# A change to a kernel

A Trainium2 kernel in raw Bass. Each change is traced through the code before it is run; then its result is given, and at the end why.

## The reference

~~~python
import numpy as np
import jax
import jax.numpy as jnp
def _softmax(x, axis=-1):
    return jax.nn.softmax(x, axis=axis)
def _gelu(x):
    return jax.nn.gelu(x, approximate=True)
def _silu(x):
    return jax.nn.silu(x)
def _sigmoid(x):
    return jax.nn.sigmoid(x)
def _layernorm(x, axis=-1, eps=1e-05):
    m = jnp.mean(x, axis=axis, keepdims=True)
    v = jnp.var(x, axis=axis, keepdims=True)
    return (x - m) / jnp.sqrt(v + eps)
def _scatter_add(tgt, idx, src, axis=0):
    return tgt.at[idx].add(src)
def _segment_sum(src, seg, n):
    return jax.ops.segment_sum(src, seg, n)
kernel_name = 'mk_macaron_d1_jaxref_r4_0aabdf'
def setup_inputs(seed: int=0):
    np.random.seed(seed)
    _w = jnp.asarray
    def _L0_attn_setup():
        import jax, jax.numpy as jnp
        import numpy as np
        import math
        D_MODEL = 512
        NUM_HEADS = 16
        HEAD_DIM = D_MODEL // NUM_HEADS
        key = jax.random.key(seed)
        k_x, k_wqkv, k_bqkv, k_wo, k_bo = jax.random.split(key, 5)
        B, S = (2, 512)
        scale = 1.0 / math.sqrt(D_MODEL)
        return {'x': jax.random.normal(k_x, (B, S, D_MODEL), dtype=jnp.float32), 'w_qkv': jax.random.normal(k_wqkv, (3 * D_MODEL, D_MODEL), dtype=jnp.float32) * scale, 'b_qkv': jax.random.normal(k_bqkv, (3 * D_MODEL,), dtype=jnp.float32) * 0.01, 'w_out': jax.random.normal(k_wo, (D_MODEL, D_MODEL), dtype=jnp.float32) * scale, 'b_out': jax.random.normal(k_bo, (D_MODEL,), dtype=jnp.float32) * 0.01}
    _L0_attn_in = _L0_attn_setup()
    def _L0_ffn_setup():
        import jax, jax.numpy as jnp
        import numpy as np
        BLOCK_SIZE = 32
        HIDDEN_SIZE = 512
        MLP_DIM = 4096
        NVFP4_LUT = jnp.array([0.0, 0.5, 1.0, 1.5, 2.0, 3.0, 4.0, 6.0, 0.0, -0.5, -1.0, -1.5, -2.0, -3.0, -4.0, -6.0], dtype=jnp.float32)
        def dequant_nvfp4(W_packed, scales, block=BLOCK_SIZE):
            N = W_packed.shape[0]
            low = W_packed & 15
            high = W_packed >> 4 & 15
            idx = jnp.stack([low, high], axis=-1).reshape(N, -1)
            vals = NVFP4_LUT[idx]
            K = vals.shape[1]
            vals = vals.reshape(N, K // block, block) * scales[:, :, None]
            return vals.reshape(N, K)
        key = jax.random.key(seed)
        ks = jax.random.split(key, 7)
        x = jax.random.normal(ks[0], (4, 32, HIDDEN_SIZE), dtype=jnp.float32)
        gate_W_packed = jax.random.randint(ks[1], (MLP_DIM, HIDDEN_SIZE // 2), 0, 64, dtype=jnp.int32)
        gate_scales = jax.random.uniform(ks[2], (MLP_DIM, HIDDEN_SIZE // BLOCK_SIZE), dtype=jnp.float32) * 0.1 + 0.001
        up_W_packed = jax.random.randint(ks[3], (MLP_DIM, HIDDEN_SIZE // 2), 0, 64, dtype=jnp.int32)
        up_scales = jax.random.uniform(ks[4], (MLP_DIM, HIDDEN_SIZE // BLOCK_SIZE), dtype=jnp.float32) * 0.1 + 0.001
        down_W_packed = jax.random.randint(ks[5], (HIDDEN_SIZE, MLP_DIM // 2), 0, 64, dtype=jnp.int32)
        down_scales = jax.random.uniform(ks[6], (HIDDEN_SIZE, MLP_DIM // BLOCK_SIZE), dtype=jnp.float32) * 0.1 + 0.001
        return {'x': x, 'gate_W_packed': gate_W_packed, 'gate_scales': gate_scales, 'up_W_packed': up_W_packed, 'up_scales': up_scales, 'down_W_packed': down_W_packed, 'down_scales': down_scales}
    _L0_ffn_in = _L0_ffn_setup()
    _d = {'L0_attn_x': _L0_attn_in['x'], 'L0_attn_w_qkv': _L0_attn_in['w_qkv'], 'L0_attn_b_qkv': _L0_attn_in['b_qkv'], 'L0_attn_w_out': _L0_attn_in['w_out'], 'L0_attn_b_out': _L0_attn_in['b_out'], 'L0_ffn_gate_W_packed': _L0_ffn_in['gate_W_packed'], 'L0_ffn_gate_scales': _L0_ffn_in['gate_scales'], 'L0_ffn_up_W_packed': _L0_ffn_in['up_W_packed'], 'L0_ffn_up_scales': _L0_ffn_in['up_scales'], 'L0_ffn_down_W_packed': _L0_ffn_in['down_W_packed'], 'L0_ffn_down_scales': _L0_ffn_in['down_scales']}
    _x0 = _d['L0_attn_x']
    _d['L0_attn_x'] = jax.random.normal(jax.random.fold_in(jax.random.key(seed), 1), (1, 2048, 512), dtype=_x0.dtype)
    del _x0
    return _d
def reference(L0_attn_x, L0_attn_w_qkv, L0_attn_b_qkv, L0_attn_w_out, L0_attn_b_out, L0_ffn_gate_W_packed, L0_ffn_gate_scales, L0_ffn_up_W_packed, L0_ffn_up_scales, L0_ffn_down_W_packed, L0_ffn_down_scales):
    def _L0_attn_ref(x, w_qkv, b_qkv, w_out, b_out):
        import jax, jax.numpy as jnp
        import numpy as np
        import math
        D_MODEL = 512
        NUM_HEADS = 16
        HEAD_DIM = D_MODEL // NUM_HEADS
        B, S, D = x.shape
        H, Hd = (NUM_HEADS, HEAD_DIM)
        qkv = jnp.einsum('bsd,ed->bse', x, w_qkv) + b_qkv
        qkv = qkv.reshape(B, S, 3, H, Hd)
        q = jnp.transpose(qkv[:, :, 0], (0, 2, 1, 3))
        k = jnp.transpose(qkv[:, :, 1], (0, 2, 1, 3))
        v = jnp.transpose(qkv[:, :, 2], (0, 2, 1, 3))
        scores = jnp.einsum('bhqd,bhkd->bhqk', q, k) / math.sqrt(Hd)
        causal = jnp.triu(jnp.full((S, S), -jnp.inf, dtype=scores.dtype), k=1)
        scores = scores + causal[None, None]
        attn = jax.nn.softmax(scores, axis=-1)
        out = jnp.einsum('bhqk,bhkd->bhqd', attn, v)
        out = jnp.transpose(out, (0, 2, 1, 3)).reshape(B, S, D)
        return jnp.einsum('bsd,ed->bse', out, w_out) + b_out
    def _L0_ffn_ref(x, gate_W_packed, gate_scales, up_W_packed, up_scales, down_W_packed, down_scales):
        import jax, jax.numpy as jnp
        import numpy as np
        BLOCK_SIZE = 32
        HIDDEN_SIZE = 512
        MLP_DIM = 4096
        NVFP4_LUT = jnp.array([0.0, 0.5, 1.0, 1.5, 2.0, 3.0, 4.0, 6.0, 0.0, -0.5, -1.0, -1.5, -2.0, -3.0, -4.0, -6.0], dtype=jnp.float32)
        def dequant_nvfp4(W_packed, scales, block=BLOCK_SIZE):
            N = W_packed.shape[0]
            low = W_packed & 15
            high = W_packed >> 4 & 15
            idx = jnp.stack([low, high], axis=-1).reshape(N, -1)
            vals = NVFP4_LUT[idx]
            K = vals.shape[1]
            vals = vals.reshape(N, K // block, block) * scales[:, :, None]
            return vals.reshape(N, K)
        B, S, H = x.shape
        xt = x.reshape(B * S, H)
        Wg = dequant_nvfp4(gate_W_packed, gate_scales)
        Wu = dequant_nvfp4(up_W_packed, up_scales)
        Wd = dequant_nvfp4(down_W_packed, down_scales)
        gate = jnp.einsum('th,nh->tn', xt, Wg)
        up = jnp.einsum('th,nh->tn', xt, Wu)
        gelu = jnp.tanh(0.7978845608028654 * (gate + 0.044715 * gate ** 3)) * gate * 0.5 + gate * 0.5
        inter = gelu * up
        out = jnp.einsum('tn,hn->th', inter, Wd)
        return out.reshape(B, S, H)
    x = L0_attn_x
    x = x + 0.5 * _L0_ffn_ref(_layernorm(x, axis=-1), L0_ffn_gate_W_packed, L0_ffn_gate_scales, L0_ffn_up_W_packed, L0_ffn_up_scales, L0_ffn_down_W_packed, L0_ffn_down_scales)
    x = x + _L0_attn_ref(_layernorm(x, axis=-1), L0_attn_w_qkv, L0_attn_b_qkv, L0_attn_w_out, L0_attn_b_out)
    x = x + 0.5 * _L0_ffn_ref(_layernorm(x, axis=-1), L0_ffn_gate_W_packed, L0_ffn_gate_scales, L0_ffn_up_W_packed, L0_ffn_up_scales, L0_ffn_down_W_packed, L0_ffn_down_scales)
    return x
_drawn_inputs = setup_inputs
def setup_inputs(seed=0):
    import zlib
    import numpy as np
    out = dict(_drawn_inputs(seed))
    spreads = {}
    factors = {'L0_attn_w_qkv': 8.0, 'L0_attn_b_qkv': 8.0, 'L0_attn_w_out': 8.0, 'L0_attn_b_out': 200.0}
    for name, (base, spread) in spreads.items():
        noise = np.random.default_rng([zlib.crc32(name.encode()), seed]).standard_normal(out[name].shape)
        drawn = base * np.exp(spread * noise) if base else spread * noise
        out[name] = jnp.asarray(drawn.astype(out[name].dtype))
    for name, factor in factors.items():
        out[name] = (out[name] * factor).astype(out[name].dtype)
    return out
~~~

## The kernel

This version passes the check below. Parts that the changes do not touch are left out, as marked.

~~~python
from contextlib import ExitStack
import concourse.bass as bass
from concourse import mybir
ALU = mybir.AluOpType
ACT = mybir.ActivationFunctionType
AX = mybir.AxisListType
F32 = mybir.dt.float32
F32R = mybir.dt.float32r
F16 = mybir.dt.float16
BF16 = mybir.dt.bfloat16
I32 = mybir.dt.int32
P = 128
TOKENS = 2048
D = 512
KT = D // P
TB = 512
# ... lines 17 to 25 left out
HEADS = 16
HD = D // HEADS
# ... lines 28 to 36 left out
MASKED = -1e30
def f32(ap):
    return ap.bitcast(F32)
def cols(i, n):
    return slice(i * n, (i + 1) * n)
def split_products(pe, out, w_high, w_low, x_high, x_low, first, last):
    pe.matmul(out, w_high, x_high, start=first, stop=False, skip_group_check=True)
    pe.matmul(out, w_high, x_low, start=False, stop=False, skip_group_check=True)
    return pe.matmul(out, w_low, x_high, start=False, stop=last, skip_group_check=True)
class Norm:
    def __init__(self, nc, ctx, tag, x, x_high, x_low, centred, squares, pairs, std, averager, eps,
                 mean_bank, var_bank, x_loaded):
        def sem(name):
            return ctx.enter_context(nc.semaphore(f"{tag}_{name}"))
# ... lines 51 to 55 left out
        self.constants_ready = sem("constants_ready")
# ... lines 57 to 67 left out
    def sum_pairs(self, engine, tb):
# ... lines 69 to 72 left out
        engine.tensor_tensor(self.pairs, self.x[:, 0:2, cols(tb, TB)], self.x[:, 2:4, cols(tb, TB)],
                             ALU.add).then_inc(self.pairs_ready, 1)
    def mean(self, pe, tb):
        if tb == 0:
            pe.wait_ge(self.constants_ready, 2)
# ... lines 78 to 80 left out
        for k in range(2):
            last = pe.matmul(self.mean_bank[tb % 2], self.averager[:], self.pairs[:, k, :],
                             start=(k == 0), stop=(k == 1))
        last.then_inc(self.mean_ready, 1)
    def centre(self, dve, tb):
# ... lines 86 to 88 left out
        dve.tensor_tensor(self.centred[tb % 2], self.x[:, :, cols(tb, TB)],
                          self.mean_bank[tb % 2].unsqueeze(1).broadcast_to([P, KT, TB]),
                          ALU.subtract).then_inc(self.centred_ready, 1)
    def square(self, act, tb):
# ... lines 93 to 98 left out
    def sum_square_pairs(self, dve, tb):
        dve.wait_ge(self.squares_ready, KT * (tb + 1))
        dve.tensor_tensor(self.squares[:, 0:2, :], self.squares[:, 0:2, :], self.squares[:, 2:4, :],
                          ALU.add).then_inc(self.square_pairs_ready, 1)
    def variance(self, pe, tb):
# ... lines 104 to 106 left out
        for k in range(2):
            last = pe.matmul(self.var_bank[tb % 2], self.averager[:], self.squares[:, k, :],
                             start=(k == 0), stop=(k == 1))
        last.then_inc(self.variance_ready, 1)
# ... lines 111 to 122 left out
    def high(self, act, tb):
        for k in range(KT):
            act.wait_ge(self.normed_ready, KT * tb + k + 1)
            act.activation(self.x_high[:, k, cols(tb, TB)], self.centred[tb % 2][:, k, :], ACT.Copy)\
               .then_inc(self.high_ready, 1)
    def low(self, pool, tb):
        for k in range(KT):
            pool.wait_ge(self.high_ready, KT * tb + k + 1)
            pool.tensor_tensor(self.x_low[:, k, cols(tb, TB)], self.centred[tb % 2][:, k, :],
                               f32(self.x_high[:, k, cols(tb, TB)]), ALU.subtract).then_inc(self.low_ready, 1)
def ffn(nc, tag, x, bank, packed, scales, x_in, x_out):
    with ExitStack() as ctx:
        def sb(name, shape, dtype):
            return ctx.enter_context(nc.sbuf_tensor(f"{tag}_{name}", shape, dtype))
        def sem(name):
            return ctx.enter_context(nc.semaphore(f"{tag}_{name}"))
# ... lines 139 to 144 left out
        with ExitStack() as overlaid:
            def norm_sb(name, shape):
                return overlaid.enter_context(nc.sbuf_tensor(f"{tag}_{name}", shape, F32))
# ... lines 148 to 162 left out
        square = [gelu[:, n, :] for n in range(2)]
# ... lines 164 to 187 left out
        def _(sp):
# ... lines 189 to 193 left out
            if x_in is not None:
                sp.dma_start(x[:, :, cols(0, TB)], x_in[:, :, cols(0, TB)]).then_inc(x_loaded[0], 16)
            for piece in range(NPIECE):
                load_words(0, piece)
            if x_in is not None:
                for tb in range(1, NTB):
                    sp.dma_start(x[:, :, cols(tb, TB)], x_in[:, :, cols(tb, TB)]).then_inc(x_loaded[tb], 16)
            with sp.Fori(1, NGROUP) as g:
# ... lines 202 to 204 left out
            if x_out is not None:
                for tb in range(NTB):
                    for k in range(KT):
                        st = NTB * (NGROUP - 1) + tb
                        sp.wait_ge(down_free, KT * st + KT + k + 1)
                        sp.dma_start(x_out[:, k, cols(tb, TB)], x[:, k, cols(tb, TB)]).then_inc(stored, 16)
                sp.wait_ge(stored, 16 * NTB * KT)
        @block.tensor
        def _(pe):
            def gate_up_tile(gg, s, tb, m, first=False, norm=False):
                if not first:
                    pe.wait_ge(product_ready, 16 * gg + (8 * s + 2 * tb + m - 1))
                for out, piece in ((gate_bank[m], GATE), (up_bank[m], UP)):
                    if m == 0 and tb == 0:
                        pe.wait_ge(w_low_ready, 6 * gg + (3 * s + piece + 1))
                    for k in range(KT):
                        if norm and m == 0 and piece == GATE:
                            pe.wait_ge(n.low_ready, KT * tb + k + 1)
                        c, b = divmod(k, 2)
                        w = slice(c * GROUP + m * P, c * GROUP + (m + 1) * P)
                        last = split_products(
                            pe, out, w_high[s][:, b, piece, w], w_low[s][:, b, piece, w],
                            x_high[:, k, cols(tb, TB)], x_low[:, k, cols(tb, TB)],
                            k == 0, k == KT - 1)
                last.then_inc(gate_up_ready, 1)
# ... lines 230 to 232 left out
            def down(gg, s, tb):
# ... lines 234 to 236 left out
                for k in range(KT):
                    pe.wait_ge(down_free, 32 * gg + (16 * s + 4 * tb + k + 1))
                    for m in range(2):
                        last = split_products(
                            pe, down_bank[k], w_high[s][:, m, DOWN, cols(k, P)],
                            w_low[s][:, m, DOWN, cols(k, P)],
                            inner[:, tb % 2, m, 0, :], inner[:, tb % 2, m, 1, :], m == 0, m == 1)
                    last.then_inc(down_ready, 1)
# ... lines 245 to 272 left out
            with pe.Fori(1, NGROUP // 2 - 1) as gg:
# ... lines 274 to 278 left out
        def _(dve):
# ... lines 280 to 302 left out
            def gelu_tiles(gg, s, tb, tiles=range(2), first=False):
                for m in tiles:
                    i = 8 * s + 2 * tb + m
                    dve.wait_ge(square_ready, 16 * gg + (i + 1))
                    dve.scalar_tensor_tensor(out=cubic[m], in0=square[m], scalar=1.0 / GELU_A,
                                             in1=gate_bank[m], op0=ALU.add, op1=ALU.mult)\
                       .then_inc(cubic_ready, 1)
                    dve.wait_ge(tanh_ready, 16 * gg + (i + 1))
                    dve.scalar_tensor_tensor(out=cubic[m], in0=square[m], scalar=1.0,
                                             in1=gate_bank[m], op0=ALU.add, op1=ALU.mult)\
# ... lines 313 to 318 left out
            def add_down(gg, s, tb):
                for k in range(KT):
                    dve.wait_ge(down_ready, 32 * gg + (16 * s + 4 * tb + k + 1))
                    dve.scalar_tensor_tensor(out=x[:, k, cols(tb, TB)], in0=down_bank[k],
                                             scalar=FFN_BACK, in1=x[:, k, cols(tb, TB)],
                                             op0=ALU.mult, op1=ALU.add).then_inc(down_free, 1)
# ... lines 325 to 333 left out
            dve.memset(averager[:], 1.0 / D).then_inc(n.constants_ready, 1)
            dve.memset(eps[:], EPS).then_inc(n.constants_ready, 1)
# ... lines 336 to 367 left out
            with dve.Fori(1, NGROUP // 2 - 1) as gg:
# ... lines 369 to 373 left out
        def _(act):
# ... lines 375 to 379 left out
            def gelu_tiles(gg, s, tb, tiles=range(2), after_down=None):
                for m in tiles:
                    i = 8 * s + 2 * tb + m
                    act.wait_ge(gate_up_ready, 16 * gg + (i + 1))
                    act.activation(square[m], gate_bank[m], ACT.Square, scale=CODE).then_inc(square_ready, 1)
                    act.wait_ge(cubic_ready, 16 * gg + (i + 1))
                    act.activation(square[m], cubic[m], ACT.Tanh, scale=GELU_C * GELU_A * CODE)\
# ... lines 387 to 399 left out
            act.wait_ge(n.constants_ready, 2)
            weight_high(0, 0, GATE)
            n.square(act, 0)
            weight_high(0, 0, UP)
            n.standard_deviation(act, 0)
            n.square(act, 1)
# ... lines 406 to 409 left out
            n.square(act, 2)
            gelu_tiles(0, 0, 0)
            n.standard_deviation(act, 2)
            n.square(act, 3)
# ... lines 414 to 425 left out
            with act.Fori(1, NGROUP // 2 - 1) as gg:
# ... lines 427 to 431 left out
        def _(pool):
# ... lines 433 to 470 left out
            with pool.Fori(1, NGROUP // 2 - 1) as gg:
# ... lines 472 to 475 left out
def tiles_of_block(b):
# ... lines 477 to 479 left out
    spread = [kt for j in range(4) for kt in (2 * j, 2 * j + 1, diagonal[j])]
    return spread + list(range(8, 4 * b))
LANES = [[(b, kt) for b in lane for kt in tiles_of_block(b)] for lane in ((3, 0), (2, 1))]
TILES = [tile for pair in zip(*LANES) for tile in pair]
BLOCKS = (3, 2, 1, 0)
RANK = {b: BLOCKS.index(b) for b in BLOCKS}
CHUNKS = [(b, qt, c) for b in BLOCKS for qt in range(4 * b, 4 * b + 4) for c in range(b + 1)]
SLOTS = len(TILES)
FIRST_OF_BLOCK = [[tile[0] for tile in TILES].index(b) for b in BLOCKS]
LAST_OF_BLOCK = [max(t for t in range(SLOTS) if TILES[t][0] == b) for b in BLOCKS]
LAST_CHUNK = {b: max(m for m in range(SLOTS) if CHUNKS[m][0] == b) for b in BLOCKS}
BANKS = [(3, 2), (0, 1)]
BANK_OF = {b: e for e, pair in enumerate(BANKS) for b in pair}
BANK_DONE = [max(t for t in range(SLOTS) if BANK_OF[TILES[t][0]] == e) for e in range(2)]
SCORE_BANKS = 3
# ... lines 495 to 500 stand in the diff
MAXED_AT = {[t for t in range(SLOTS) if LAST_CHUNK[b] in chunks_of_slot(t)][0]: b for b in BLOCKS}
ROWS_AT = {t + ROWS_AFTER: b for t, b in MAXED_AT.items()}
ITEMS = [item for t in range(SLOTS)
         for item in [("chunk", m) for m in chunks_of_slot(t)] + ([("rows", ROWS_AT[t])] if t in ROWS_AT else [])]
MAX_BANKS = 3
DIAGONAL = [m for m in range(SLOTS) if CHUNKS[m][2] == CHUNKS[m][0]]
def max_bank_of(s, item):
    return (len(ITEMS) * s + ITEMS.index(item)) % MAX_BANKS
class Heads:
    STACK = 3 * HD
    ROWS = STACK + 2
    LOAD = 7 * 16
    def __init__(self, nc, ctx, max_bank, qk_parts, v_parts):
        def sb(name, shape, dtype):
            return ctx.enter_context(nc.sbuf_tensor(name, shape, dtype))
        def sem(name):
            return ctx.enter_context(nc.semaphore(name))
        self.queries, self.keys, self.values = [], [], []
        with ExitStack() as overlaid:
            self.norm_centred = overlaid.enter_context(nc.sbuf_tensor("qkv_centred", [P, 2, KT, TB], F32))
            self.norm_pairs = overlaid.enter_context(nc.sbuf_tensor("qkv_pairs", [P, 2, TB], F32))
        self.add_slot(nc, ctx)
        self.max_bank, self.qk_parts, self.v_parts = max_bank, qk_parts, v_parts
        self.chunk_max = sb("chunk_max", [P, 2, 4, NTB], F32)
        self.minus_max = sb("minus_max", [P, 2, 4], F32)
# ... lines 526 to 537 stand in the diff
            self.wv_low = overlaid.enter_context(nc.sbuf_tensor("wv_low", [P, KT, D], F32R))
        self.add_slot(nc, ctx)
        self.filled = sem("filled")
        self.constants_ready = sem("heads_constants_ready")
        self.loaded = [sem(f"head_loaded{i}") for i in range(3)]
        self.max_scores_ready = sem("max_scores_ready")
        self.max_taken = sem("max_taken")
        self.max_steps = sem("max_steps")
        self.max_parts_ready = sem("max_parts_ready")
        self.rows_in_bank = sem("rows_in_bank")
        self.rows_ready = sem("rows_ready")
    def add_slot(self, nc, ctx):
        i = len(self.queries)
        self.queries.append(ctx.enter_context(nc.sbuf_tensor(f"queries{i}", [self.ROWS, TOKENS], F32R)))
        self.keys.append(ctx.enter_context(nc.sbuf_tensor(f"keys{i}", [self.ROWS, TOKENS], F32R)))
        self.values.append(ctx.enter_context(nc.sbuf_tensor(f"values{i}", [P, TT, VCOLS], F32)))
        ctx.enter_context(nc.sbuf_tensor(f"values_pad{i}", [P, TT, HD], F32))
    def fill_ones(self, engine, i):
        engine.memset(f32(self.keys[i][self.STACK:self.ROWS, :]), 1.0).then_inc(self.constants_ready, 1)
        engine.memset(self.values[i][:, :, HD:VCOLS], 1.0).then_inc(self.constants_ready, 1)
    def load(self, sp, h, i):
        for part, row in ((0, 0), (1, HD), (0, 2 * HD)):
            sp.dma_start(f32(self.queries[i][row:row + HD, :]),
                         self.qk_parts[part, bass.ds(h * HD, HD), :]).then_inc(self.loaded[i], 16)
        for part, row in ((0, 0), (0, HD), (1, 2 * HD)):
            sp.dma_start(f32(self.keys[i][row:row + HD, :]),
# ... lines 564 to 566 left out
    def wait_for_max_bank(self, pe, hp, s, item):
        before = len(ITEMS) * s + ITEMS.index(item) - MAX_BANKS
# ... lines 569 to 571 left out
        if kind == "chunk":
            pe.wait_ge(self.max_taken, 120 * hp + (SLOTS * s + j + 1))
        else:
            pe.wait_ge(self.rows_ready, 12 * hp + (NTB * s + RANK[j] + 1))
    def max_chunk(self, pe, hp, s, m):
# ... lines 577 to 581 left out
        width = TB if c < b else (qt % 4 + 1) * P
        out = self.max_bank[max_bank_of(s, ("chunk", m))]
        last = pe.matmul(out[:, 0:width], self.queries[i][0:self.STACK, cols(qt, P)],
                         self.keys[i][0:self.STACK, c * TB:c * TB + width], start=True, stop=True,
                         skip_group_check=True)
        last.then_inc(self.max_scores_ready, 1)
    def rows(self, pe, hp, s, b):
        pe.wait_ge(self.max_parts_ready, 12 * hp + (4 * s + RANK[b] + 1))
        self.wait_for_max_bank(pe, hp, s, ("rows", b))
        for j in range(4):
            last = pe.matmul(self.max_bank[max_bank_of(s, ("rows", b))][0:2, cols(j, P)],
                             self.max_parts[:, b % 2, j, :], self.ident_r[:],
                             start=True, stop=True, skip_group_check=True)
        last.then_inc(self.rows_in_bank, 1)
    def take_max(self, dve, hp, s, m):
        b, qt, c = CHUNKS[m]
        dve.wait_ge(self.max_scores_ready, 120 * hp + (SLOTS * s + m + 1))
        width = TB if c < b else (qt % 4 + 1) * P
        scores = self.max_bank[max_bank_of(s, ("chunk", m))][:, 0:width]
        chunk_max = self.chunk_max[:, b % 2, qt % 4, c:c + 1]
        if c < b:
            dve.tensor_reduce(chunk_max, scores, AX.X, ALU.max).then_inc(self.max_taken, 1)
        else:
            d = DIAGONAL.index(m)
            if d >= 2:
                dve.wait_ge(self.max_taken, 120 * hp + (SLOTS * s + DIAGONAL[d - 2] + 1))
            elif s >= 1:
                dve.wait_ge(self.max_taken, 120 * hp + (SLOTS * (s - 1) + DIAGONAL[d - 2] + 1))
            dve.memset(self.token[:, d:d + 1], 0.0)
            dve.tensor_tensor_reduce(out=self.masked[:, d % 2, 0:width], in0=scores, in1=self.query_mask[:, TB - width:TB],
                                     scale=1.0, scalar=MASKED, op0=ALU.add, op1=ALU.max,
                                     accum_out=chunk_max).then_inc(self.max_taken, 1)
    def split_max(self, dve, hp, s, b):
        n = 4 * s + RANK[b]
        dve.wait_ge(self.max_taken, 120 * hp + (SLOTS * s + LAST_CHUNK[b] + 1))
        dve.tensor_reduce(self.minus_max[:, b % 2, :], self.chunk_max[:, b % 2, :, 0:b + 1], AX.X, ALU.max,
                          negate=True).then_inc(self.max_steps, 1)
        dve.wait_ge(self.max_steps, 24 * hp + (2 * n + 1))
        if n >= 2:
            dve.wait_ge(self.rows_in_bank, 12 * hp + (n - 1))
        dve.tensor_copy(self.max_parts[:, b % 2, :, 0], self.minus_max[:, b % 2, :]).then_inc(self.max_steps, 1)
        dve.wait_ge(self.max_steps, 24 * hp + (2 * n + 2))
        dve.tensor_tensor(self.max_parts[:, b % 2, :, 1], self.minus_max[:, b % 2, :],
                          f32(self.max_parts[:, b % 2, :, 0]), ALU.subtract).then_inc(self.max_parts_ready, 1)
    def store_rows(self, act, hp, s, b):
        act.wait_ge(self.rows_in_bank, 12 * hp + (4 * s + RANK[b] + 1))
        act.activation(self.queries[s % 3][self.STACK:self.ROWS, cols(b, TB)],
# ... lines 629 to 638 left out
def project_in(nc, x, bank, w_v, b_v, w_qk, b_qk, qk_parts, v_parts, heads):
    with ExitStack() as ctx:
        def sb(name, shape, dtype):
            return ctx.enter_context(nc.sbuf_tensor(name, shape, dtype))
        def sem(name):
            return ctx.enter_context(nc.semaphore(name))
        ITEM_BANKS = 4
# ... lines 646 to 678 left out
        def _(sp):
# ... lines 680 to 688 left out
            def store_tile(ep, s, tb):
                sp.wait_ge(part_low_ready, 8 * ep + (4 * s + tb + 1))
                sp.dma_start(
                    qk_parts[:, bass.ds(P * ep + s * D, P), cols(tb, TB)].rearrange("l e t -> e l t"),
# ... lines 693 to 703 left out
            with sp.Fori(2, NTILES // 2) as ep:
# ... lines 705 to 710 left out
        def _(pe):
            def value_items(tts):
                for tt in tts:
                    tb, token_tile = divmod(tt, NTB)
                    if tt >= ITEM_BANKS:
                        pe.wait_ge(full_ready, tt - ITEM_BANKS + 1)
                    for k in range(KT):
                        if token_tile == 0:
                            pe.wait_ge(n.low_ready, KT * tb + k + 1)
                        pe.matmul(bank[tt % ITEM_BANKS], x_high[:, k, cols(tt, P)], wv_high[:, k, :],
                                  start=(k == 0), stop=False)
                        pe.matmul(bank[tt % ITEM_BANKS], x_low[:, k, cols(tt, P)], wv_high[:, k, :],
                                  start=False, stop=False)
                        last = pe.matmul(bank[tt % ITEM_BANKS], x_high[:, k, cols(tt, P)], wv_low[:, k, :],
                                         start=False, stop=(k == KT - 1))
                    last.then_inc(item_ready, 1)
# ... lines 727 to 739 left out
            for ep in range(NTILES // 2):
                for s in range(2):
                    pe.wait_ge(wt_low_ready, 2 * ep + (s + 1))
                    for tb in range(NTB):
                        pe.wait_ge(full_ready, 8 * ep + (TT + 4 * s + tb - ITEM_BANKS + 1))
                        for k in range(KT):
                            last = split_products(pe, bank[tb], wt_high[s][:, k, :], wt_low[s][:, k, :],
                                                  x_high[:, k, cols(tb, TB)], x_low[:, k, cols(tb, TB)],
                                                  k == 0, k == KT - 1)
                        last.then_inc(item_ready, 1)
# ... lines 750 to 756 stand in the diff
        @block.vector
        def _(dve):
            dve.memset(averager[:], 1.0 / D).then_inc(n.constants_ready, 1)
            dve.memset(eps[:], EPS).then_inc(n.constants_ready, 1)
            def value_items(tts):
                for tt in tts:
                    dve.wait_ge(item_ready, tt + 1)
                    if tt >= ITEM_BANKS:
                        dve.wait_ge(stored[tt % ITEM_BANKS], 16 * (tt // ITEM_BANKS))
                    dve.tensor_tensor(f32(parts[:, tt % ITEM_BANKS, 0, :]), bank[tt % ITEM_BANKS], v_bias[:],
                                      ALU.add)\
# ... lines 768 to 775 left out
            n.centre(dve, 2)
            dve.wait_ge(bias_loaded, 32)
            value_items(range(0, 3))
            n.sum_square_pairs(dve, 2)
            value_items(range(3, 4))
            n.centre(dve, 3)
            n.scale(dve, 2)
            n.sum_square_pairs(dve, 3)
            value_items(range(4, 8))
            n.scale(dve, 3)
# ... lines 786 to 795 stand in the diff
                        i = TT + 4 * s + tb
                        dve.wait_ge(item_ready, 8 * ep + (i + 1))
                        if 8 * ep + 4 * s + tb >= 2:
                            dve.wait_ge(part_low_ready, 8 * ep + (4 * s + tb - 1))
                        dve.tensor_scalar(full[:, tb % 2, :], bank[tb],
                                          qk_bias[:, 2 * ep + s:2 * ep + s + 1], None, ALU.add)\
                           .then_inc(full_ready, 1)
                        for kind, j in head_items_after(ep, s, tb):
                            if kind == "chunk":
                                heads.take_max(dve, 0, 0, j)
                                if j == LAST_CHUNK[CHUNKS[j][0]]:
                                    heads.split_max(dve, 0, 0, CHUNKS[j][0])
        @block.scalar
        def _(act):
# ... lines 810 to 826 left out
            act.wait_ge(n.constants_ready, 2)
            n.square(act, 0)
# ... lines 829 to 831 left out
            n.square(act, 1)
# ... lines 833 to 835 left out
            n.square(act, 2)
            n.standard_deviation(act, 2)
            n.square(act, 3)
# ... lines 839 to 846 left out
        def _(pool):
# ... lines 848 to 859 left out
                        pool.tensor_tensor(parts[:, tb, 1, :], full[:, tb % 2, :],
                                           f32(parts[:, tb, 0, :]), ALU.subtract).then_inc(part_low_ready, 1)
            n.sum_pairs(pool, 1)
            n.sum_pairs(pool, 2)
            pool.wait_ge(wv_high_ready, 1)
            pool.tensor_tensor(wv_low[:], wv[:], f32(wv_high[:]), ALU.subtract).then_inc(wv_low_ready, 1)
            n.low(pool, 0)
            n.sum_pairs(pool, 3)
            n.low(pool, 1)
            n.low(pool, 2)
# ... lines 870 to 882 stand in the diff
            with pool.Fori(0, NTILES // 2 - 1) as ep:
                pair(ep, False)
            pair(NTILES // 2 - 1, True)
class OutProjection:
    def __init__(self, nc, ctx):
        def sb(name, shape, dtype):
            return ctx.enter_context(nc.sbuf_tensor(name, shape, dtype))
        def sem(name):
            return ctx.enter_context(nc.semaphore(name))
# ... lines 892 to 895 left out
        self.inverse_all = sb("inverse_all", [P, HEADS * TOKENS // P], F32)
# ... lines 897 to 911 left out
EARLY_HEADS = range(0, HEADS - HPT)
LAST_HEADS = range(HEADS - HPT, HEADS)
EARLY = KT - 1
def load_from_heads(queue, o, o_heads, tb, tiles, loaded):
    queue.dma_start(o.from_heads[:, tb % 2, tiles, :],
                    o_heads.rearrange("(k p) t -> p k t", p=P)[:, tiles, cols(tb, TB)]).then_inc(loaded, 16)
def load_inverse(queue, o, inverses, tb, k, loaded):
    queue.dma_start(o.inverse[:, tb % 2, k, :],
                    inverses[cols(k, HPT), cols(tb, TB)].unsqueeze(1).broadcast_to([HPT, HD, TB]))\
# ... lines 921 to 924 left out
    queue.dma_start(tile if to_chip else rows, rows if to_chip else tile).then_inc(moved, 16)
def attention(nc, bank, o_heads, sums, inverses, w_out, b_out, heads, o):
    with ExitStack() as ctx:
        def sb(name, shape, dtype):
            return ctx.enter_context(nc.sbuf_tensor(name, shape, dtype))
        def sem(name):
            return ctx.enter_context(nc.semaphore(name))
        heads.add_slot(nc, ctx)
        ROWS, queries, keys, values = heads.ROWS, heads.queries, heads.keys, heads.values
# ... lines 934 to 942 stand in the diff
        block = ctx.enter_context(nc.Block())
        @block.sync
        def _(sp):
            def store(h0, s, banks=range(2)):
                for e in banks:
                    sp.wait_ge(out_free, 2 * h0 + (2 * s + e + 1 + 2))
                    for lane in (1, 0):
                        b = BANKS[e][lane]
                        row = lane * LANE
                        sp.dma_start(o_heads[bass.ds(h0 * HD + s * HD, HD), cols(b, TB)],
                                     heads_out[row:row + HD, e, :]).then_inc(out_stored[e], 16)
                        sp.dma_start(sums[bass.ds(h0 + s, 1), cols(b, TB)],
# ... lines 955 to 958 left out
            with sp.Fori(0, HEADS // 3 - 1) as hp:
# ... lines 960 to 962 left out
            store(HEADS - 4, 0)
            heads.load(sp, HEADS - 1, 0)
# ... lines 965 to 969 left out
            store(HEADS - 4, 1)
            store(HEADS - 4, 2)
            sp.wait_ge(o.inverse_ready, 1)
            move_sums(sp, o, inverses, EARLY_HEADS, False, o.inverse_stored)
            store(HEADS - 4, 3, [0])
# ... lines 975 to 977 left out
                    load_inverse(sp, o, inverses, tb, k, o.early_loaded[tb])
            store(HEADS - 4, 3, [1])
            for i in range(2):
                sp.wait_ge(out_stored[i], 64 * (HEADS + 1))
        @block.tensor
        def _(pe):
            def scores(hp, s, t, first=False):
                b, kt = TILES[t]
                i = s % 3
# ... lines 987 to 1005 stand in the diff
                if t in FIRST_OF_BLOCK:
# ... lines 1007 to 1012 stand in the diff
                                 probs[:, t % RING, 0:TB - off], start=(t in FIRST_OF_BLOCK),
                                 stop=(t in LAST_OF_BLOCK), skip_group_check=True)
                if t in BANK_DONE:
                    last.then_inc(out_ready, 1)
            def head(hp, s, has_next):
                for t in range(SLOTS):
                    if t + AHEAD < SLOTS:
                        scores(hp, s, t + AHEAD)
                    elif has_next:
                        scores(hp, s + 1, t + AHEAD - SLOTS)
                    if has_next:
                        for m in chunks_of_slot(t):
                            heads.max_chunk(pe, hp, s + 1, m)
                        if t in ROWS_AT:
                            heads.rows(pe, hp, s + 1, ROWS_AT[t])
                    if t % BATCH == BATCH - 1:
                        for u in range(t + 1 - BATCH, t + 1):
                            with_values(hp, s, u)
            for t in range(AHEAD):
                scores(0, 0, t, first=True)
            with pe.Fori(0, HEADS // 3) as hp:
                for s in range(3):
                    head(hp, s, True)
            head(HEADS // 3, 0, False)
        @block.vector
        def _(dve):
            def head(hp, s):
                for t in range(SLOTS):
                    for m in chunks_of_slot(t):
                        heads.take_max(dve, hp, s + 1, m)
                    if t in MAXED_AT:
                        heads.split_max(dve, hp, s + 1, MAXED_AT[t])
            heads.fill_ones(dve, 2)
            with dve.Fori(0, HEADS // 3) as hp:
                for s in range(3):
                    head(hp, s)
            dve.wait_ge(o.sums_loaded, 16)
            early, _ = o.inverse_tile(EARLY_HEADS)
            dve.reciprocal(early, early).then_inc(o.inverse_ready, 1)
        @block.scalar
        def _(act):
            def exps(hp, s, t):
                b, kt = TILES[t]
                width = TB - max(0, kt * P - b * TB)
                act.wait_ge(scores_ready, 120 * hp + (SLOTS * s + t + 1))
                source = score_bank[(SLOTS * s + t) % SCORE_BANKS][:, 0:width]
                act.activation(probs[:, t % RING, 0:width], source, ACT.Exp, scale=SM_SCALE)\
                   .then_inc(probs_ready, 1)
            def take_out(hp, s, e):
                act.wait_ge(out_ready, 6 * hp + (2 * s + e + 1))
                act.wait_ge(out_stored[e], 192 * hp + 64 * (s + 1))
                act.activation(heads_out[:, e, :], out_bank[e][0:LANE + VCOLS, :], ACT.Copy).then_inc(out_free, 1)
            def head(hp, s, has_next):
                for t in range(SLOTS):
                    if t + AHEAD < SLOTS:
                        exps(hp, s, t + AHEAD)
                    elif has_next:
                        exps(hp, s + 1, t + AHEAD - SLOTS)
                    if has_next and t in ROWS_AT:
                        heads.store_rows(act, hp, s + 1, ROWS_AT[t])
                    if t % BATCH == BATCH - 1:
                        for e in range(2):
                            if t - BATCH < BANK_DONE[e] <= t:
                                take_out(hp, s, e)
            for t in range(AHEAD):
                exps(0, 0, t)
            with act.Fori(0, HEADS // 3) as hp:
                for s in range(3):
                    head(hp, s, True)
            act.wait_ge(o.wo_loaded, 16)
            act.activation(o.wo_high[:], o.wo[:], ACT.Copy).then_inc(o.wo_high_ready, 1)
# ... lines 1084 to 1092 stand in the diff
STEPS += [(tb, k) for tb in range(2, NTB) for k in range(KT)]
def steps_to(tb, k):
    return STEPS.index((tb, k)) + 1
def project_out(nc, x, bank, o_heads, sums, inverses, o):
    with ExitStack() as ctx:
        def sb(name, shape, dtype):
            return ctx.enter_context(nc.sbuf_tensor(name, shape, dtype))
        def sem(name):
            return ctx.enter_context(nc.semaphore(name))
        from_heads, inverse = o.from_heads, o.inverse
# ... lines 1103 to 1127 left out
        def _(pe):
            def step(tb, k, f, last_of_tile):
                last = split_products(pe, bank[(KT * tb + f) % 8], o.wo_high[:, k, cols(f, P)],
                                      o.wo_low[:, k, cols(f, P)], normed_high[:, tb % 2, k, :],
                                      normed_low[:, tb % 2, k, :], k == 0, k == KT - 1)
                if last_of_tile:
                    last.then_inc(out_tile_ready, 1)
# ... lines 1135 to 1147 left out
        def _(dve):
# ... lines 1149 to 1158 left out
            def update(tb):
                for f in range(KT):
                    t = KT * tb + f
                    dve.wait_ge(out_tile_ready, t + 1)
                    dve.scalar_tensor_tensor(out=x[:, f, cols(tb, TB)], in0=bank[t % 8],
                                             scalar=o.out_bias[:, f:f + 1], in1=x[:, f, cols(tb, TB)],
                                             op0=ALU.add, op1=ALU.add).then_inc(x_updated, 1)
# ... lines 1166 to 1179 left out
        def _(act):
            move_sums(act, o, sums, LAST_HEADS, True, o.sums_loaded)
            for n, (tb, k) in enumerate(STEPS):
# ... lines 1183 to 1194 left out
        def _(pool):
            for n, (tb, k) in enumerate(STEPS):
# ... lines 1197 to 1201 left out
        heads = Heads(nc, ctx, bank[4:7], qk_parts, v_parts)
# ... lines 1203 to 1206 left out
def build(nc, x_in, packed, scales, w_v, b_v, w_qk, b_qk, w_out, b_out, out):
# ... lines 1208 to 1210 left out
    v_parts = scratch("v_parts", (HEADS, P, TT, HD))
    o_heads = scratch("o_heads", (D, TOKENS))
    sums = scratch("sums", (HEADS, TOKENS))
    inverses = scratch("inverses", (HEADS, TOKENS))
# ... lines 1215 to 1269 left out
~~~

## The check

Each version is built for the chip and then run in the instruction-level simulator with its race detector on. The run must end, and the outputs must be finite and agree with the reference within bounds. A version can fail by a data race, a semaphore race, a deadlock, NaN or inf, wrong values, a read of memory that it has not written, or a refusal by the build. The simulator fills memory that was never written with NaN and refuses most reads of bytes that still belong to an earlier tile.

## Change 1, to the kernel above

~~~diff
--- before.py
+++ after.py
@@ -495,6 +495,7 @@
 BATCH = 4
 AHEAD = 4
 RING = AHEAD + BATCH
+DIAGONAL_TILES = [t for t in range(SLOTS) if TILES[t][1] >= 4 * TILES[t][0]]
 ROWS_AFTER = 4
 def chunks_of_slot(t):
     return [m for m in range(SLOTS) if m * (SLOTS - ROWS_AFTER) // SLOTS == t]
@@ -526,12 +527,10 @@
         self.max_parts = sb("max_parts", [P, 2, 4, 2], F32R)
         self.ident = sb("ident", [P, P], F32)
         self.ident_r = sb("ident_r", [P, P], F32R)
-        self.ident_b = sb("ident_b", [P, P], BF16)
-        self.key_mask = sb("key_mask", [P, P], F32)
         self.query_mask = sb("query_mask", [P, TB], F32)
         self.masked = sb("masked", [P, 2, TB], F32)
         self.token = sb("token", [P, len(DIAGONAL)], F32)
-        self.key_mask_b = sb("key_mask_b", [P, P], BF16)
+        self.mask_pad = sb("mask_pad", [P, 256], F32)
         with ExitStack() as overlaid:
             self.wv = overlaid.enter_context(nc.sbuf_tensor("wv", [P, KT, D], F32))
             self.wv_high = overlaid.enter_context(nc.sbuf_tensor("wv_high", [P, KT, D], F32R))
@@ -750,7 +749,7 @@
                         for kind, j in head_items_after(ep, s, tb):
                             if kind == "chunk":
                                 if j == 0:
-                                    pe.wait_ge(heads.constants_ready, 7)
+                                    pe.wait_ge(heads.constants_ready, 5)
                                 heads.max_chunk(pe, 0, 0, j)
                             else:
                                 heads.rows(pe, 0, 0, j)
@@ -786,10 +785,8 @@
             value_items(range(8, TT))
             heads.fill_ones(dve, 0)
             heads.fill_ones(dve, 1)
-            dve.wait_ge(heads.filled, 6)
+            dve.wait_ge(heads.filled, 4)
             dve.tensor_copy(heads.ident_r[:], heads.ident[:]).then_inc(heads.constants_ready, 1)
-            dve.tensor_copy(heads.ident_b[:], heads.ident[:]).then_inc(heads.constants_ready, 1)
-            dve.tensor_copy(heads.key_mask_b[:], heads.key_mask[:]).then_inc(heads.constants_ready, 1)
             for ep in range(NTILES // 2):
                 for s in range(2):
                     for tb in range(NTB):
@@ -870,13 +867,10 @@
             n.low(pool, 3)
             tile_low(0, 0)
             pool.memset(heads.ident[:], 0.0).then_inc(heads.filled, 1)
-            pool.memset(heads.key_mask[:], 0.0).then_inc(heads.filled, 1)
             pool.memset(heads.query_mask[:], 0.0).then_inc(heads.filled, 1)
-            pool.wait_ge(heads.filled, 3)
+            pool.wait_ge(heads.filled, 2)
             pool.affine_select(out=heads.ident[:], in_=heads.ident[:], compare_op=ALU.not_equal, fill=1.0, base=0,
                                pattern=[[-1, P]], channel_multiplier=1).then_inc(heads.filled, 1)
-            pool.affine_select(out=heads.key_mask[:], in_=heads.key_mask[:], compare_op=ALU.is_ge, fill=MASKED, base=0,
-                               pattern=[[1, P]], channel_multiplier=-1).then_inc(heads.filled, 1)
             pool.affine_select(out=heads.query_mask[:, TB - P:TB], in_=heads.query_mask[:, TB - P:TB],
                                compare_op=ALU.is_ge, fill=MASKED, base=0, pattern=[[-1, P]],
                                channel_multiplier=1).then_inc(heads.filled, 1)
@@ -934,9 +928,11 @@
         probs = sb("probs", [P, RING, TB], F32)
         heads_out = sb("heads_out", [LANE + VCOLS, 2, TB], F32)
         start = sb("start", [P, 3], F32)
+        wait_token = sb("wait_token", [P, len(DIAGONAL_TILES)], F32)
         score_bank, out_bank = bank[0:SCORE_BANKS], [bank[3], bank[7]]
         scores_ready = sem("scores_ready")
         probs_ready = sem("probs_ready")
+        probs_masked = sem("probs_masked")
         out_ready = sem("out_ready")
         out_free = sem("out_free")
         out_stored = [sem(f"out_stored{i}") for i in range(2)]
@@ -987,19 +983,14 @@
                 if t in FIRST_OF_BLOCK:
                     pe.wait_ge(heads.rows_ready, 12 * hp + (4 * s + RANK[b] + 1))
                     if s == 2 and t == 0:
-                        pe.wait_ge(heads.constants_ready, 9)
+                        pe.wait_ge(heads.constants_ready, 7)
                 if not (first and t < SCORE_BANKS):
                     pe.wait_ge(probs_ready, 120 * hp + (SLOTS * s + t - SCORE_BANKS + 1))
                 q0 = max(b * TB, kt * P)
                 width = (b + 1) * TB - q0
                 out = score_bank[(SLOTS * s + t) % SCORE_BANKS]
-                last = pe.matmul(out[:, 0:width], keys[i][0:ROWS, cols(kt, P)],
-                                 queries[i][0:ROWS, q0:q0 + width], start=True, stop=(kt < 4 * b),
-                                 skip_group_check=True)
-                if kt >= 4 * b:
-                    last = pe.matmul(out[:, 0:P], heads.ident_b[:], heads.key_mask_b[:],
-                                     start=False, stop=True, skip_group_check=True)
-                last.then_inc(scores_ready, 1)
+                pe.matmul(out[:, 0:width], keys[i][0:ROWS, cols(kt, P)], queries[i][0:ROWS, q0:q0 + width],
+                          start=True, stop=True, skip_group_check=True).then_inc(scores_ready, 1)
             def with_values(hp, s, t):
                 b, kt = TILES[t]
                 i = s % 3
@@ -1007,6 +998,9 @@
                     pe.wait_ge(out_free, 6 * hp + (2 * s + BANK_OF[b] + 1))
                 if t % BATCH == 0:
                     pe.wait_ge(probs_ready, 120 * hp + (SLOTS * s + t + BATCH))
+                    masked = sum(1 for u in DIAGONAL_TILES if u < t + BATCH)
+                    if any(u >= t for u in DIAGONAL_TILES[:masked]):
+                        pe.wait_ge(probs_masked, 48 * hp + (16 * s + masked))
                 off = max(0, kt * P - b * TB)
                 row = t % 2 * LANE
                 last = pe.matmul(out_bank[BANK_OF[b]][row:row + VCOLS, off:TB], values[i][:, kt, :],
@@ -1084,9 +1078,22 @@
             head(HEADS // 3, 0, False)
         @block.gpsimd
         def _(pool):
+            def mask(hp, s):
+                for j, t in enumerate(DIAGONAL_TILES):
+                    if j >= 2 or s >= 1:
+                        pool.wait_ge(probs_masked, 48 * hp + (16 * s + j - 1))
+                    pool.wait_ge(probs_ready, 120 * hp + (SLOTS * s + t + 1))
+                    pool.memset(wait_token[:, j:j + 1], 0.0)
+                    square = probs[:, t % RING, 0:P]
+                    pool.affine_select(out=square, in_=square, compare_op=ALU.is_ge, fill=0.0, base=0,
+                                       pattern=[[1, P]], channel_multiplier=-1).then_inc(probs_masked, 1)
             pool.memset(start[:, 0:1], 0.0).then_inc(out_free, 2)
             pool.memset(start[:, 1:2], 0.0).then_inc(out_stored[0], 64)
             pool.memset(start[:, 2:3], 0.0).then_inc(out_stored[1], 64)
+            with pool.Fori(0, HEADS // 3) as hp:
+                for s in range(3):
+                    mask(hp, s)
+            mask(HEADS // 3, 0)
             pool.wait_ge(o.wo_high_ready, 1)
             pool.tensor_tensor(o.wo_low[:], o.wo[:], f32(o.wo_high[:]), ALU.subtract).then_inc(o.wo_low_ready, 1)
 STEPS = [(tb, k) for tb in range(2) for k in range(EARLY)] + [(tb, k) for tb in range(2) for k in range(EARLY, KT)]
~~~

### Trace

1. The hunks, in order.
- `DIAGONAL_TILES` is added: the slots whose tile has `kt >= 4*b`.
- `Heads` loses `ident_b` (256 B per partition), `key_mask` (512 B) and `key_mask_b` (256 B). It gains `mask_pad` `[P, 256]` F32 (1024 B).
- PE in `project_in` waits `constants_ready` 5, was 7.
- DVE waits `filled` 4, was 6, and two tensor_copy instructions go.
- Pool loses the memset and the affine_select of `key_mask`; its own wait becomes 2.
- `attention` gains `wait_token` (16 floats) and the semaphore `probs_masked`.
- `scores` waits `constants_ready` 7, was 9, and the mask matmul into the score bank goes.
- `with_values` gains a wait on `probs_masked`.
- Pool gains `mask(hp, s)`, an in-place affine_select on `probs[:, t % RING, 0:P]`.

2. Constants. `filled` now receives memset `ident`, memset `query_mask`, select `ident`, select `query_mask`: 4, with the inner wait at 2 after the two memsets. `constants_ready` receives 2 from `fill_ones(dve, 0)`, 2 from `fill_ones(dve, 1)` and 1 from `ident_r`: 5. Then `fill_ones(dve, 2)` in `attention` makes 7. Each wait equals a full total, so no subset meets it. No printed line still names `ident_b`, `key_mask` or `key_mask_b`. Left-out lines cannot be checked.

3. Space. 256 + 512 + 256 = 1024 B removed, `mask_pad` adds 1024 B. `wait_token` adds 16 × 4 = 64 B. The full total cannot be formed, and the growth is small. `mask_pad` is never read in the printed lines.

4. Counts. Blocks 0 to 3 have 4, 8, 12 and 16 tiles: `SLOTS` = 40, so 120 per three heads. Each block has 4 diagonal tiles, so there are 16 per head and 48 per trip. The loop runs hp = 0..4 with s = 0..2, then `mask(5, 0)`: 15 + 1 = 16 heads. The last increment brings `probs_masked` to 256, and PE's last possible wait is 48·5 + 16 = 256. The sums agree.

5. Does PE read a square before it is masked? `LANES` zips (3,0) with (2,1), starting (3,0),(2,0),(3,1),(2,1),(3,diagonal),(2,diagonal). The first batch, slots 0..3, has no diagonal tile, so `any(u >= t ...)` is false and no wait is issued. Batch t = 4 covers slots 4..7: `masked` counts diagonals with u < 8, here slots 4 and 5, and PE waits 2 at hp = 0, s = 0. In general every diagonal in the batch is included in the count, and Pool increments in slot order. For the last batch t = 36, u < 40 gives 16. If that batch has no diagonal there is no wait, and no mask is needed there. The read is ordered.

6. Does Act overwrite a ring slot that Pool is still masking? The slot is `t % 8`, and 40 is a multiple of 8, so heads line up. `scores(t + 8)` is issued at loop position t + 4, after the batch that holds t. That batch waited on `probs_masked` covering t. Act's `exps(t + 8)` waits `scores_ready` from that later matmul. The Trainium skill's TensorE page states that matmuls start and complete in program order, so `with_values(t)` has also finished reading. Ordered, across head borders too.

7. Does Pool read before Act has written? `pool.wait_ge(probs_ready, 120 * hp + (SLOTS * s + t + 1))` covers exactly exp t, and only Act increments it. The square is columns 0:P, and the smallest diagonal width is TB − 3·128 = 128, so the read is inside what Act wrote. In the same instruction input and output coincide, and each Q7 core serves its own partitions. Two masks may be outstanding through `j - 1`. For j = 2 the wait is 1, met by mask 0. At s = 1, j = 0 the wait is 15, which leaves mask 15 outstanding. At hp ≥ 1, s = 0, j < 2 there is no such wait, but Pool last waited for 48·hp − 2 and different slots are protected by `probs_ready`. `wait_token` columns are rewritten only a head later, after those waits. No race found.

8. Is there a cycle? Pool waits on Act, Act waits on PE's scores, and PE's batch t..t+3 waits on masks of tiles up to t+3. Scores up to t+7 precede that batch, so the exps needed by the masks can run. Nothing Act needs for those exps comes after the mask wait. Pool's `out_free` and `out_stored` seeds stay before the masks. `wo_high_ready` is awaited only after the final mask, and Act sets it before its last head without waiting for Pool's `wo_low`. No cycle.

9. Operand and orientation. affine_select acts on F32 SBUF, not PSUM, so Pool may touch it. In scores, partitions are keys and columns are queries from `q0 = kt * P`. Pattern `[[1, P]]` with multiplier −1 gives query − key ≥ 0 kept, and fill 0 elsewhere. This is the pattern that `key_mask` had. The mask is right after the exponential, provided the selection replaces the value.

10. What does the exponential now see? Before, `key_mask_b` added −1e30 to future keys in PSUM before `ACT.Exp`, so the result was 0. Now the future keys enter Exp raw. The row offset is `minus_max`, and `take_max` builds it with `query_mask`, so it is the maximum over permitted keys only. It does not bound future ones.

11. Size of that excess. The check multiplies `w_qkv` by 8. A layer-normed row has norm near √512, and each weight has spread 8/√512, so an entry of q or k has spread near 8. A product over 32 dimensions has spread 64·√32, and after division by √32 it is about 64. For query 0 in tile kt = 0, the maximum is the single score s00. The other 127 keys give s0j − s00 with spread near 90 and a largest value well above 150. fp32 exp exceeds its range at about 88.7. Many early queries in 16 heads share this, so Act certainly writes +inf into `probs[:, t % RING, 0:P]` for tile (0, 0), and probably elsewhere.

12. Does the inf reach an output? The select with fill 0.0 replaces it before PE reads, and the off-diagonal part of each tile stays below the permitted maximum. If affine_select is a true selection, `o_heads` and `sums` stay finite. The inf nevertheless stands in the result of Act's instruction and is then Pool's input. The Trainium skill does not say how affine_select treats an infinite input it discards. The printed check speaks of finite outputs, and the failure class also covers inf on the way.

13. Weighing. Ordering, counts, orientation and space close. The riskiest new access is Pool's in-place select, ordered by the `probs_ready` wait before it and the `probs_masked` wait after it. The one certain departure is an overflow of `ACT.Exp` to inf on future keys, in the first head on every schedule. Whether it stops the run depends on the simulator accepting a transient inf. The forecast is non-finite values on the way, with a substantial chance that the selection hides them and the version passes.

Verdict before the run: it produces NaN or inf (chance of passing: 42 in 100).

### Result

The version produced NaN or inf.

~~~text
NonfiniteError: dt.float32@psum_set+1024:[[4096, 128], [1, 512]]_acted has 69 nonfinite elements, 0.10528564453125%
~~~

## Trying a fix

Steps 10 and 11 found this: `ACT.Exp` overflows on future keys. The message's `_acted` names the output; 69 is 0.10528564453125% of 128 × 512 entries. A repair must bound diagonal scores before the exponential, because Pool's later selection cannot cure the overflow itself.

~~~diff
--- before.py
+++ after.py
@@ -934,4 +934,5 @@
         probs_ready = sem("probs_ready")
         probs_masked = sem("probs_masked")
+        scores_clamped = sem("scores_clamped")
         out_ready = sem("out_ready")
         out_free = sem("out_free")
@@ -1051,5 +1052,11 @@
                 act.wait_ge(scores_ready, 120 * hp + (SLOTS * s + t + 1))
                 source = score_bank[(SLOTS * s + t) % SCORE_BANKS][:, 0:width]
-                act.activation(probs[:, t % RING, 0:width], source, ACT.Exp, scale=SM_SCALE)\
+                scale = SM_SCALE
+                if t in DIAGONAL_TILES:
+                    clamped = probs[:, t % RING, 0:width]
+                    act.activation(clamped, source, ACT.Relu, scale=-1.0).then_inc(scores_clamped, 1)
+                    act.wait_ge(scores_clamped, 48 * hp + (16 * s + DIAGONAL_TILES.index(t) + 1))
+                    source, scale = clamped, -SM_SCALE
+                act.activation(probs[:, t % RING, 0:width], source, ACT.Exp, scale=scale)\
                    .then_inc(probs_ready, 1)
             def take_out(hp, s, e):
~~~

`Relu` of the negated score followed by `Exp` with `-SM_SCALE` gives the exponential of min(score, 0). Permitted scores are at most zero apart from rounding, so they keep their values, and future keys give at most 1 before Pool clears them. The new semaphore ends at 256 and orders the in-place read. The remaining risks are a race in the Pool masking that the overflow hid, or a space or semaphore total on left-out lines. Chance of passing: 83 in 100.

The patched version passed the check.

The message gives an access in PSUM, 512 columns wide, so its `_acted` marks the value that an activation made from a PSUM operand; it does not name `probs`, the head or the tile. The scores themselves were finite. The run confirms that clamping them at zero before the exponential lets the version pass, and that Pool's masking after it raises no fault in the simulator; the patched version was not run on a chip. It cures the fault, because the clamped value that `ACT.Exp` reads on a diagonal tile is at least zero and is scaled by `-SM_SCALE`, so the exponent is now at most zero. It adds one Act instruction per diagonal tile, with a wait for it, and flattens any positive rounding excess of a permitted score to zero.

## Why change 1 failed

The deciding rule comes from the message: an activation result, the `_acted` value, must be finite even if a later instruction would discard it. Pool's `affine_select` waits on `probs_ready`, so it always comes after that result.

Before the change, on a diagonal tile, the matmul of `ident_b` and `key_mask_b`, with `stop=True`, followed the scores into the same bank, and only it raised `scores_ready`. Act therefore never read an unmasked future key there.

On a chip the inf would also arise in `probs`. If the select discards it, the output stays finite; this was not run.

The trace in hindsight. The forecast was right. Steps 10 and 11 decided it, and both hold.

Step 12's open doubt, whether a transient inf is tolerated, is settled for this checker: it stops at Act's result. Whether the selection would have hidden the inf stays open, because the patched version no longer produces one. Step 11's "well above 150" was an estimate; the message gives a count of nonfinite elements, not their exponents. Step 5 rests partly on the left-out lines of `tiles_of_block`, and step 3 could form no space total; the patched version's run raised no fault of order or space. The trace named no second fault, and none showed.

To carry over. When a causal mask moves from before `ACT.Exp` to after it, check whether the subtracted row maximum also covers the masked keys; if it covers only permitted ones, bound the excess from the input scaling against about 88.7 for fp32.
